# A change to a kernel

A Trainium2 kernel in Tile. Each change is traced through the code before it is run; then its result is given, and at the end why.

## The inputs

From the reference program:

~~~python
kernel_name = 'mk_flamingo_gated_d2_seqx_r4_c6ae40'
~~~

The reference program's inputs, by name, type and shape:

~~~text
x: float32 [16, 128, 512]
ctx_512: float32 [16, 128, 128]
g_xattn: float32 [2]
g_ffn: float32 [2]
L0_xattn_Wq: float32 [2048, 512]
L0_xattn_w_kc_q: float32 [16, 128, 384]
L0_xattn_w_kc_kv: float32 [16, 128, 128]
L0_xattn_W_qr: float32 [16, 384, 64]
L0_xattn_W_kr: float32 [16, 128, 64]
L0_xattn_Wo: float32 [512, 2048]
L0_ffn_Wr: float32 [512, 8]
L0_ffn_br: float32 [8]
L0_ffn_W1: float32 [512, 2048]
L0_ffn_b1: float32 [2048]
L0_ffn_W2: float32 [2048, 512]
L0_ffn_b2: float32 [512]
L0_ffn_A1: float32 [8, 16, 512]
L0_ffn_B1: float32 [8, 2048, 16]
L0_ffn_A2: float32 [8, 16, 2048]
L0_ffn_B2: float32 [8, 512, 16]
L1_xattn_Wq: float32 [512, 512]
L1_xattn_Wkv_expand: float32 [1024, 128]
L1_xattn_Wout: float32 [512, 512]
L1_ffn_U: float32 [8, 512, 64]
L1_ffn_V: float32 [8, 64, 512]
L1_ffn_W1: float32 [512, 512]
L1_ffn_b1: float32 [512]
L1_ffn_W2: float32 [512, 8]
L1_ffn_b2: float32 [8]
~~~

## The kernel

This version passes the check below. Parts that the changes do not touch are left out, as marked.

~~~python
from contextlib import ExitStack
import concourse.bass as bass
import concourse.tile as tile
from concourse import mybir
from concourse.bass import ts
from concourse.masks import make_causal_mask, make_identity
from concourse._compat import with_exitstack
F32 = mybir.dt.float32
AF = mybir.ActivationFunctionType
ALU = mybir.AluOpType
AX = mybir.AxisListType
PSUM = bass.MemoryType.PSUM
P = 128
NB = 16
D = 512
ND = D // P
GB = 4
NG = NB // GB
GT = GB * P
H = 16
NPAIR = H // 2
R = 64
QC = 3
FF = 2048
NF = FF // P
E = 8
ER = 16
LORA_SCALE = 2.0
HD = 32
# ... lines 30 to 32 left out
AHEAD = 2
# ... lines 34 to 37 left out
def kernel_body(
    ctx: ExitStack,
    tc: tile.TileContext,
    x, kvc, g_x, g_f,
    wq, wcqT, wqr, wckv, woT, wkr, sin_t, cos_t,
# ... lines 43 to 46 left out
):
    nc = tc.nc
    const = ctx.enter_context(tc.tile_pool(name="const", bufs=1))
    xp = ctx.enter_context(tc.tile_pool(name="xp", bufs=1))
    wp = ctx.enter_context(tc.tile_pool(name="wp", bufs=1))
    lnp = ctx.enter_context(tc.tile_pool(name="lnp", bufs=2))
    ps_mm = ctx.enter_context(tc.tile_pool(name="ps_mm", bufs=4, space=PSUM))
    ps_tr = ctx.enter_context(tc.tile_pool(name="ps_tr", bufs=2, space=PSUM))
    ps_acc = ctx.enter_context(tc.tile_pool(name="ps_acc", bufs=2, space=PSUM))
    def mm_tile(name):
        return ps_mm.tile([P, 512], F32, tag="mm", name=name)
    def tr_tile(name):
        return ps_tr.tile([P, 512], F32, tag="tr", name=name)
    def acc_tile(name):
        return ps_acc.tile([P, 512], F32, tag="acc", name=name)
    flip = [0]
    def evacuate(dst, src):
        flip[0] ^= 1
        if flip[0]:
            nc.vector.tensor_copy(dst, src)
        else:
            nc.scalar.copy(dst, src)
    ident = const.tile([P, P], F32, name="ident")
    make_identity(nc, ident)
    mv1 = const.tile([P, NB, 2], F32, name="mv1")
    rstd1 = const.tile([P, NB], F32, name="rstd1")
    eps_t = const.tile([P, 1], F32, name="eps_t")
    nc.gpsimd.memset(eps_t, EPS)
# ... lines 75 to 90 stand in the diff
    bias2_sb = const.tile([P, D], F32, name="bias2_sb")
    mw2_sb = const.tile([P, ND, K2], F32, name="mw2_sb")
    mb1_sb = const.tile([P, ND], F32, name="mb1_sb")
    mb2_sb = const.tile([P, K2], F32, name="mb2_sb")
    def layernorm_T(layer, g):
        n = f"{layer}_{g}"
        xnT = lnp.tile([P, ND, GT], F32, tag="xnT", name=f"xnT_{n}", bufs=1)
# ... lines 98 to 104 stand in the diff
        nc.vector.reciprocal(rstd, rstd)
# ... lines 106 to 112 stand in the diff
            for c in range(ND):
                nc.tensor.transpose(tr[:, ts(c, P)], xn[:, ts(c, P)], ident)
            evacuate(xnT[:, :, ts(i, P)], tr.rearrange("p (c t) -> p c t", t=P))
        return xnT
    ordered = [False]
    def matmul(*args, **kw):
        ins = nc.tensor.matmul(*args, **kw)
        if ordered[0]:
            tc.keep_in_program_order(ins)
    def transpose(*args):
        ins = nc.tensor.transpose(*args)
        if ordered[0]:
            tc.keep_in_program_order(ins)
    def send(dst, src):
        ins = nc.sync.dma_start(out=dst, in_=src)
        if ordered[0]:
            tc.keep_in_program_order(ins)
    def residual(b, ps, gate):
        nc.vector.scalar_tensor_tensor(xt[b], ps, gate, xt[b], ALU.mult, ALU.add)
    def exp_normalised(small, src, dst, n):
# ... lines 133 to 137 left out
        for i in range(4):
            nc.scalar.activation(
                dst[:, ts(i, P)], src[:, ts(i, P)], AF.Exp,
                bias=nmx[:, i : i + 1], accum_out=den[:, i : i + 1],
            )
        rden = small.tile([P, 4], F32, tag="rden", name=f"rden_{n}")
        nc.vector.reciprocal(rden, den)
        d3 = dst.rearrange("p (i l) -> p i l", l=P)
        nc.gpsimd.tensor_tensor(
            d3, d3, rden.unsqueeze(2).to_broadcast([P, 4, P]), ALU.mult
# ... lines 148 to 155 stand in the diff
    def measure(g):
        q = Group()
        q.g = g
        q.mv = lnp.tile([P, GB, 2], F32, tag="mv", name=f"mv_f0_{g}")
        for i in range(GB):
            st = lnp.tile([P, 6], F32, tag="st", name=f"st_f0_{g}_{i}")
            nc.vector.bn_stats(st, xt[g * GB + i])
            nc.vector.bn_aggr(q.mv[:, i, :], st)
        q.rstd = lnp.tile([P, GB], F32, tag="rstd", name=f"rstd_f0_{g}")
        nc.scalar.activation(q.rstd, q.mv[:, :, 1], AF.Sqrt, bias=eps_t)
        nc.vector.reciprocal(q.rstd, q.rstd)
        return q
    def blocks(q, xb, behind=None):
        q.xb = xb
        for i in range(GB):
            xn = lnp.tile([P, D], F32, tag="xn", name=f"xn_f0_{q.g}_{i}")
            nc.vector.tensor_scalar(
                xn, xt[q.g * GB + i], q.mv[:, i, 0:1], q.rstd[:, i : i + 1],
                ALU.subtract, ALU.mult,
            )
            turned = nc.vector.transpose(
                xb[:, :, i, :], xn.rearrange("p (c t) -> p c t", t=P)
            )
            if behind is not None:
                tc.add_manual_dep(
                    turned.ins, behind.ins.name,
# ... lines 182 to 185 left out
    def turn_blocks(q):
        q.xnT = lnp.tile([P, ND, GT], F32, tag="xnT", name=f"xnT_f0_{q.g}", bufs=1)
        whole = q.xnT.rearrange("p c (i t) -> p (c i) t", i=GB)
        mine = q.xb.rearrange("p c i t -> p (c i) t")
        for t in range(NK):
            for k in range(NK):
                send(whole[ts(k, BK), :, ts(t, BK)], mine[ts(t, BK), :, ts(k, BK)])
    def route(q):
        g, xnT = q.g, q.xnT
        r_ps = mm_tile(f"r_ps{g}")
        for i in range(GB):
            for c in range(ND):
                matmul(
                    r_ps[:, ts(i, E)], xnT[:, c, ts(i, P)], wr_sb[:, c, :],
                    start=(c == 0), stop=(c == ND - 1),
                )
        def small(name, w=E):
            shape = [P, GB, w] if w > 1 else [P, GB]
            return bp.tile(shape, F32, tag=name, name=f"{name}_{g}")
# ... lines 205 to 207 left out
        nc.vector.tensor_tensor(
            pr, r_ps[:, : GB * E].rearrange("p (i e) -> p i e", e=E),
            br_sb.unsqueeze(1).to_broadcast([P, GB, E]), ALU.add,
# ... lines 211 to 216 left out
        nc.vector.tensor_reduce(tot, pr, AX.X, ALU.add)
        nc.vector.reciprocal(tot, tot)
        nc.vector.tensor_tensor(pr, pr, per_token(tot), ALU.mult)
        w_k = []
        trio = bp.tile([P, 3, GB, E], F32, tag="trio", name=f"trio_{g}")
        for k in range(2):
# ... lines 223 to 226 left out
            nc.vector.tensor_tensor(
                sel, sel, order.unsqueeze(1).to_broadcast([P, GB, E]), ALU.mult
            )
            first = small(f"first{k}", 1)
            nc.vector.tensor_reduce(first, sel, AX.X, ALU.max)
            nc.vector.tensor_tensor(sel, sel, per_token(first), ALU.is_equal)
            if k == 0:
                nc.vector.scalar_tensor_tensor(pr, sel, -4.0, pr, ALU.mult, ALU.add)
            w_k.append(w)
        ratio, q.first, q.both = small("ratio", 1), small("gw0", 1), small("gws", 1)
        nc.vector.reciprocal(ratio, w_k[0])
        nc.vector.tensor_tensor(ratio, ratio, w_k[1], ALU.mult)
        nc.vector.tensor_tensor(q.both, w_k[0], w_k[1], ALU.add)
        nc.vector.tensor_scalar(q.both, q.both, gate_f[0], None, ALU.mult)
        nc.vector.tensor_scalar(q.first, w_k[0], gate_f[0], None, ALU.mult)
        nc.vector.tensor_copy(trio[:, 2], per_token(ratio))
        rows = bp.tile([P, 3 * GB * E], F32, tag="rows", name=f"rows_{g}")
        nc.vector.transpose(rows, trio.rearrange("p w i e -> p (w i e)"))
        q.chosen = wd.tile([3, GB, E, P], F32, name=f"chosen_{g}")
        by_row = q.chosen.rearrange("w i e t -> (i e) w t")
        for t in range(NK):
            send(
                by_row[:, :, ts(t, BK)],
                rows[ts(t, BK)].rearrange("p (w t) -> p w t", w=3),
            )
    def send_chosen(q):
        selT = fh.tile([P, 3, GT], F32, tag="selT", name=f"selT_{q.g}")
        flat = selT.rearrange("p w (i t) -> p (w i) t", i=GB)
        for e in range(E):
            row = q.chosen[:, :, e, :].rearrange("w i t -> (w i) t")
            send(flat[ts(e, ER)], row.partition_broadcast(ER))
        q.selT = [selT[:, w] for w in range(3)]
        q.ratioT = q.selT[2]
    def quarter_tokens(q):
        g, xnT = q.g, q.xnT
        b11, b12 = xnT[:, :2, lo], xnT[:, :2, hi]
        b21, b22 = xnT[:, 2:, lo], xnT[:, 2:, hi]
        sides = fh.tile([P, 4, 2, half], F32, tag="T", name=f"T_{g}")
        t_1, t_2, t_3, t_4 = [sides[:, n] for n in range(4)]
        nc.vector.tensor_tensor(t_1, b12, b11, ALU.subtract)
        nc.vector.tensor_tensor(t_2, b22, t_1, ALU.subtract)
        nc.gpsimd.tensor_tensor(t_3, b22, b12, ALU.subtract)
        nc.vector.tensor_tensor(t_4, b21, t_2, ALU.subtract)
        q.rhs = [b11, b21, t_4, t_1, t_2, t_3, b22]
    with tc.tile_pool(name="a0", bufs=2) as ap, tc.tile_pool(name="a0s", bufs=3) as sp:
        cos_sb = ap.tile([P, P], F32, name="cos_sb", bufs=1)
# ... lines 273 to 279 stand in the diff
            rot = ap.tile([P, GB, P], F32, tag="e", name=f"rot_{g}", bufs=3)
            half = P // 2
            cos_b = cos_sb.unsqueeze(1).to_broadcast([P, GB, P])
            nc.gpsimd.tensor_tensor(kvr, kv, cos_b, ALU.mult)
            for lo, hi in ((0, half), (half, 0)):
                nc.gpsimd.tensor_tensor(
                    rot[:, :, lo : lo + half], kv[:, :, hi : hi + half],
                    sin_sb[:, lo : lo + half].unsqueeze(1).to_broadcast([P, GB, half]),
                    ALU.mult,
                )
            nc.gpsimd.tensor_tensor(
                kvr[:, :, :half], kvr[:, :, :half], rot[:, :, :half], ALU.subtract
            )
            nc.gpsimd.tensor_tensor(
# ... lines 294 to 346 stand in the diff
                wq_p = fp.tile([P, 2, D], F32, tag="wq", name=f"wq_{p}")
                wcq_p = fp.tile([P, 2, QC, P], F32, tag="wcq", name=f"wcq_{p}")
                wqr_p = fp.tile([P, 2, QC, R], F32, tag="wqr", name=f"wqr_{p}")
                hs = slice(2 * p, 2 * p + 2)
                nc.sync.dma_start(
# ... lines 352 to 357 left out
                    out=wq_p,
                    in_=wq[2 * p * P : (2 * p + 2) * P, :].rearrange("(h p) d -> p h d", p=P),
                )
                loaded.append((wq_p, wcq_p, wqr_p))
            load_pair(0)
# ... lines 363 to 370 stand in the diff
            nc.scalar.activation(gates, gates, AF.Tanh)
            def fold_first(p):
                _, wcq_p, wqr_p = loaded[p]
                m_sb = fp.tile([P, 2, R], F32, tag="m", name=f"m_{p}")
                for j in range(2):
# ... lines 376 to 383 left out
            def fold_second(p, m_sb):
                wq_p = loaded[p][0]
                for j in range(2):
# ... lines 387 to 392 left out
                    nc.scalar.copy(
                        fq[:, :, ts(2 * p + j, R)],
# ... lines 395 to 399 left out
            kvr_0 = rope(0, kv_0)
            tr = tr_tile("kvtr_0")
            for i in range(GB):
                nc.tensor.transpose(tr[:, ts(i, P)], kvr_0[:, i, :], ident)
            kvT_0 = ap.tile([P, GT], F32, tag="kvT", name="kvT_0", bufs=1)
            evacuate(kvT_0, tr)
            for p in range(NPAIR):
                m_now = m_next
# ... lines 408 to 443 stand in the diff
            (bias1_sb, f_b1.rearrange("(c p) -> p c", p=P)),
            (bias2_sb, f_b2.partition_broadcast(P)),
            (mw2_sb, m_w2.rearrange("(c p) e -> p c e", p=P)),
            (mb1_sb, m_b1.rearrange("(c p) -> p c", p=P)),
            (mb2_sb, m_b2.partition_broadcast(P)),
        ):
            nc.sync.dma_start(out=t, in_=src)
        def latents(g):
            tr = acc_tile(f"kvtr_{g}")
            for i in range(GB):
                transpose(tr[:, ts(i, P)], roped[g][:, i, :], ident)
            kvT = ap.tile([P, GT], F32, tag="kvT", name=f"kvT_{g}", bufs=1)
# ... lines 456 to 472 stand in the diff
            eTs[b] = rp.tile([P, H, P], F32, tag="eT", name=f"eT_{b}")
            for t in range(4):
                e = ap.tile([P, 4 * P], F32, tag="e", name=f"e_{b}_{t}", bufs=3)
                exp_normalised(sp, scores[t], e, f"a0_{b}_{t}")
                nc.vector.transpose(
                    eb[:, 4 * t : 4 * t + 4, :], e.rearrange("p (n l) -> p n l", l=P)
                )
            ebs[b] = eb
        def carry(b):
            for q in range(NK):
                for k in range(NK):
# ... lines 484 to 490 stand in the diff
                    c_ps, roped[g][0][:, i, :],
# ... lines 492 to 514 stand in the diff
                near, far = ts(u, P), ts(u + NF // 2, P)
                for n, (half, cols) in enumerate(((0, near), (1, near), (1, far), (0, far))):
                    rows = slice(half * 2 * P, (half + 1) * 2 * P)
                    send(q[:, n], f_w1[rows, cols].rearrange("(c p) f -> p c f", p=P))
            else:
                for n in range(2):
                    rows = slice((u - NF // 2 + n * NF // 2) * P, (u - NF // 2 + n * NF // 2 + 1) * P)
                    send(
                        q[:, 2 * n : 2 * n + 2],
                        f_w2[rows].rearrange("p (h c f) -> p h c f", h=2, c=2),
                    )
            sums = op.tile([P, 4, 2, P], F32, tag="wo", name=f"sums_{u}")
            return q, sums
        def sum_quarters(u, q, sums):
            a, b, c, d = [q[:, n] for n in range(4)]
            if u < NF // 2:
                parts = ((d, c, ALU.add), (sums[:, 0], a, ALU.subtract),
                         (a, d, ALU.subtract), (b, sums[:, 1], ALU.subtract))
            else:
                parts = ((b, a, ALU.subtract), (d, sums[:, 0], ALU.subtract),
                         (d, b, ALU.subtract), (c, sums[:, 1], ALU.subtract))
            for n, (x0, x1, what) in enumerate(parts):
                nc.gpsimd.tensor_tensor(sums[:, n], x0, x1, what)
        def keep_quarters(u, q, sums):
            if u < NF // 2:
                send(w1_kept[u][:, :3], q[:, :3])
                send(w1_kept[u][:, 3:], sums)
            else:
                c = u - NF // 2
                flat = sums.rearrange("p n c f -> p n (c f)")
                for n in range(4):
                    send(w2_kept[n][:, c, :], flat[:, n])
        w1_kept = [wd.tile([P, 7, 2, P], F32, name=f"w1_{u}") for u in range(NF // 2)]
        w2_kept = [wd.tile([P, NF // 2, D // 2], F32, name=f"w2_{n}") for n in range(4)]
        quarters = []
        def combine_next():
            t = len(quarters)
            quarters.append(load_quarters(t) if t < NF else None)
            if 1 <= t <= NF:
                sum_quarters(t - 1, *quarters[t - 1])
            if 2 <= t <= NF + 1:
                keep_quarters(t - 2, *quarters[t - 2])
        def load_up(g, m):
            w = ups[g, m] = ring1[:, m % 2, : 7 * 2 * P].rearrange(
                "p (n c f) -> p n c f", n=7, c=2
# ... lines 560 to 593 stand in the diff
                up_pools = ExitStack()
                fh = up_pools.enter_context(tc.tile_pool(name="f0h", bufs=1, side="right"))
                a1_sb = wf.tile([P, ND, E * ER], F32, name="a1_sb")
                b1_sb = wf.tile([P, FF], F32, name="b1_sb")
                a2_sb = wf.tile([P, NF, E * ER], F32, name="a2_sb")
                send(a1_sb, f_a1T.rearrange("(c p) r -> p c r", p=P))
                ring1 = wp.tile([P, 2, FF], F32, tag="w16", name="ring1")
                for m in range(2):
                    load_up(0, m)
                send(b1_sb, f_b1T)
# ... lines 604 to 634 stand in the diff
    b2_sb = fp.tile([P, D], F32, name="b2_sb")
    send(b2_sb, f_b2T)
    akv_sb = wp.tile([P, 2 * D], F32, tag="w4", name="akv_sb")
    send(akv_sb, a_wkvT)
    ring2 = wp.tile([P, 4, NF // 2, D // 2], F32, tag="w32a", name="ring2")
    s3 = ring2[:, 3]
    b2_d = fp.tile([P, D // 2], F32, name="b2_d")
    nc.vector.tensor_tensor(b2_d, b2_sb[:, : D // 2], b2_sb[:, D // 2 :], ALU.subtract)
    downs = []
    def load_down():
        n = len(downs)
        if n == 7 * NG:
            return
        w = ring2[:, n % 3]
        downs.append(w)
        near, far = f_w2[: FF // 2], f_w2[FF // 2 :]
        src = (
            near[:, lo], w2_kept[1], far[:, lo], w2_kept[2], w2_kept[0], far[:, hi],
# ... lines 653 to 656 left out
        send(w, src)
    for _ in range(3):
        load_down()
    def moments1(b):
        st = lnp.tile([P, 6], F32, tag="st", name=f"st_a1_{b}")
        nc.vector.bn_stats(st, xt[b])
        nc.vector.bn_aggr(mv1[:, b, :], st)
# ... lines 664 to 666 left out
    def spread(q):
        g = q.g
        t_ps = tr_tile(f"t_ps{g}")
        for c in range(ND):
            matmul(
                t_ps, a1_sb[:, c, :], q.xnT[:, c, :], start=(c == 0), stop=(c == ND - 1)
            )
        q.t1 = []
        for k in range(2):
            t = fh.tile([P, GT], F32, tag=f"t1_{k}", name=f"t1_{g}_{k}")
            nc.vector.scalar_tensor_tensor(
                t, t_ps, LORA_SCALE, q.selT[k], ALU.mult, ALU.mult
            )
            q.t1.append(t)
    def up_pair(q, m):
        g = q.g
        w = ups.pop((g, m))
        far = m + NF // 2
        bias, bias_f = bias1_sb[:, m : m + 1], bias1_sb[:, far : far + 1]
        ps = [tr_tile(f"hs_ps{g}_{m}_{n}") for n in range(2)]
        ps += [mm_tile(f"ht_ps{g}_{m}_{n}") for n in range(2)]
        def product(bank, cols, n):
            dst = ps[bank][:, cols]
            for c in range(2):
                matmul(dst, w[:, n, c, :], q.rhs[n][:, c, :], start=c == 0, stop=c == 1)
            return dst
# ... lines 693 to 713 left out
    def adapt_pair(q, m, bases):
        g = q.g
        if m == 0:
            q.near = fp.tile([P, NF // 2, 2, half], F32, tag="near", name=f"near_{g}")
            q.far = fp.tile([P, NF // 2, 2, half], F32, tag="far", name=f"far_{g}")
            q.s2 = fp.tile([P, NF // 2, half], F32, tag="s2", name=f"s2_{g}")
# ... lines 720 to 732 left out
        a11, a21, a22 = q.near[:, m, 0], q.near[:, m, 1], q.far[:, m, 1]
# ... lines 734 to 755 left out
    def down(q, n):
# ... lines 757 to 762 left out
        y_ps = (acc_tile if n else mm_tile)(f"fy_ps{g}_{n}")
        for i in range(2):
            dst = y_ps[:, ts(i, half)]
# ... lines 766 to 773 left out
        if n == 2:
            a12 = q.far[:, :, 0]
            nc.gpsimd.tensor_tensor(a12, a12, q.s2, ALU.subtract)
        targets = (
# ... lines 778 to 780 left out
        for i in range(2):
            for h, cols in targets:
                t = 2 * h + i
                dst = xt[g * GB + t][:, cols]
# ... lines 785 to 796 left out
    near = [False]
    def drain(dst, src):
# ... lines 799 to 802 left out
    def turned(layer, b, xn, dst):
        tr = tr_tile(f"xtr_{layer}_{b}")
        for c in range(ND):
            transpose(tr[:, ts(c, P)], xn[:, ts(c, P)], ident)
        drain(dst[:, :, ts(b % GB, P)], tr.rearrange("p (c t) -> p c t", t=P))
    kv, kvT, xa, ks, qs = {}, {}, {}, {}, {}
    def load_latents(g):
        kv[g] = le.tile([P, GB, P], F32, tag="kv", name=f"kv1_{g}", bufs=1)
        send(kv[g], kvc[g * GB : (g + 1) * GB].rearrange("b l d -> l b d"))
    def latents(g):
        tr = tr_tile(f"kv1tr_{g}")
        for i in range(GB):
            transpose(tr[:, ts(i, P)], kv[g][:, i, :], ident)
        kvT[g] = le.tile([P, GT], F32, tag="kvT", name=f"kv1T_{g}")
        drain(kvT[g], tr)
        if g + 1 < NG:
            load_latents(g + 1)
    def keys(g, c):
        k_ps = tr_tile(f"k1_ps{g}_{c}")
        matmul(k_ps, akv_sb[:, ts(c, P)], kvT[g], start=True, stop=True)
        k_c = le.tile([P, GT], F32, tag=f"k{c}", name=f"k1_{g}_{c}", bufs=1)
        drain(k_c, k_ps)
# ... lines 825 to 829 left out
    def standard(xb, g, mv, rstd, layer):
        wide = xb.rearrange("p (c i) t -> p c i t", c=ND)
        for i in range(GB):
            b = g * GB + i
            xn = lnp.tile([P, D], F32, tag="xn", name=f"xn_{layer}_{b}")
# ... lines 835 to 839 left out
        xa[g] = lnp.tile([P, ND, GT], F32, tag="xnT", name=f"xnT_a1_{g}", bufs=1)
        turn_all(xa[g].rearrange("p c (i t) -> p (c i) t", i=GB), xb)
    def queries(g, c):
        q_ps = tr_tile(f"q1_ps{g}_{c}")
# ... lines 844 to 849 left out
        drain(q_c, q_ps)
        qs.setdefault(g, []).append(q_c)
    vs, eTs, ebs, oTs = {}, {}, {}, {}
    def score(b):
        g, i = divmod(b, GB)
        v_ps = tr_tile(f"v1_ps{b}")
        matmul(
            v_ps, kvT[g][:, ts(i, P)], akv_sb[:, D:], start=True, stop=True
        )
        vs[b] = le.tile([P, D], F32, tag="v", name=f"v1_{b}", bufs=AHEAD + 1)
        nc.scalar.copy(vs[b], v_ps)
        scores = [mm_tile(f"s1_ps{b}_{j}") for j in range(4)]
        for jp in range(2):
            for c in range(ND):
                for j in (2 * jp, 2 * jp + 1):
                    rows = slice(j * HD, (j + 1) * HD)
                    matmul(
                        scores[j][:, ts(c, P)],
                        qs[g][c][rows, ts(i, P)], ks[g][c][rows, ts(i, P)],
                        start=True, stop=True,
                    )
        ebs[b] = eb
        for j in range(4):
            e = le.tile([P, 4 * P], F32, tag="e", name=f"e1_{b}_{j}", bufs=4)
            nc.vector.scalar_tensor_tensor(
                e.rearrange("p (c l) -> p c l", l=P),
                scores[j].rearrange("p (c l) -> p c l", l=P),
                scale, causal_b, ALU.mult, ALU.add,
            )
            exp_normalised(ls, e, e, f"a1_{b}_{j}")
            nc.vector.transpose(
                ebs[b][:, 4 * j : 4 * j + 4, :], e.rearrange("p (c l) -> p c l", l=P)
            )
    def carry(b):
        eTs[b] = late[:, 0] if b % 2 else eT_even
        for q in range(NK):
            for k in range(q + 1):
                send(eTs[b][ts(k, BK), :, ts(q, BK)], ebs[b][ts(q, BK), :, ts(k, BK)])
    def values(b):
        o_ps = acc_tile(f"o1_ps{b}")
# ... lines 890 to 899 left out
    def project(b):
        y_ps = acc_tile(f"y1_ps{b}")
        for c in range(ND):
            matmul(
                y_ps, oTs[b][:, ts(c, P)], aqo_sb[:, ND + c, :],
                start=(c == 0), stop=(c == ND - 1),
            )
        residual(b, y_ps, gate_x[1])
        st = lnp.tile([P, 6], F32, tag="st", name=f"st_f1_{b}")
        nc.vector.bn_stats(st, xt[b])
        nc.vector.bn_aggr(mvf[:, b, :], st)
# ... lines 911 to 941 left out
    def shares(g):
# ... lines 943 to 962 left out
        rows = ls.tile([P, GB * K2], F32, tag="rows", name=f"rows_{g}", bufs=1)
# ... lines 964 to 982 left out
    def mixture(b):
        g, i = divmod(b, GB)
        y_ps = acc_tile(f"my_ps{b}")
# ... lines 986 to 1030 left out
    for g in range(NG):
        last = g == NG - 1
        held = None
# ... lines 1034 to 1043 left out
        if last:
            deviations1(slice(0, g * GB))
            aqo_sb = wp.tile([P, 2 * ND, D], F32, tag="w16", name="aqo_sb")
            for n, w in enumerate((a_wqT, a_woT)):
                send(aqo_sb[:, n * ND : (n + 1) * ND, :], w.rearrange("(c p) d -> p c d", p=P))
        else:
# ... lines 1050 to 1052 left out
            turn_blocks(nxt)
        down(q, 0)
        adapt(q, NF // 2 - 1, held)
        bias_out(q)
        second_ranks(q)
        if last:
            break
        for n in range(1, 7):
# ... lines 1061 to 1064 left out
            elif n == 3:
                send_chosen(nxt)
            elif n == 6:
# ... lines 1068 to 1070 left out
    wf_pool.__exit__(None, None, None)
    le = ctx.enter_context(tc.tile_pool(name="l1e", bufs=2, side="right"))
    ls = ctx.enter_context(tc.tile_pool(name="l1s", bufs=3, side="right"))
# ... lines 1074 to 1076 left out
    mvf = ls.tile([P, NB, 2], F32, tag="mvf", name="mvf", bufs=1)
    rstdf = ls.tile([P, NB], F32, tag="rstdf", name="rstdf", bufs=1)
    blocks1 = [
        le.tile([P, H, P], F32, tag=tag, name=f"xb_a1_{g}", bufs=1)
        for g, tag in enumerate(("eb", "eT"))
# ... lines 1082 to 1090 left out
    latents(0)
# ... lines 1092 to 1094 left out
    eb = le.tile([P, H, P], F32, tag="eb", name="eb1", bufs=1)
    eT_even = le.tile([P, H, P], F32, tag="eT", name="eT1", bufs=1)
    nc.gpsimd.memset(eT_even, 0.0)
    score(0)
    for n in range(3, 5):
        down(q, n)
    carry(0)
    score(1)
# ... lines 1103 to 1109 stand in the diff
    nc.gpsimd.memset(late[:, 0], 0.0)
    carry(1)
    for n, w in enumerate((m_w1, m_vT, m_uT)):
        send(mw_sb[:, n * ND : (n + 1) * ND, :], w.rearrange("(c p) d -> p c d", p=P))
    standard(late[:, 1], 2, mv1, rstd1, "a1")
    for s in range(AHEAD, NB + AHEAD):
        b = s - AHEAD
        first, second, third = (0, 18, 14) if s < GB + AHEAD else (14, 28, 20)
        values(b)
        turn = s < NB and s % GB == 0
        if turn:
            latents(s // GB)
        take(s, first)
        if turn:
# ... lines 1124 to 1131 left out
        if s < NB:
            score(s)
            near[0] = True
        take(s + 0.5, second)
        near[0] = False
        project(b)
        take(s + 0.5, third)
        if s == AHEAD:
            for b1 in range(NB - GB, NB):
                moments1(b1)
            deviations1(slice(NB - GB, NB))
        if s == 6:
            standard(late[:, 1], 3, mv1, rstd1, "a1")
        elif s == 3:
# ... lines 1146 to 1148 left out
        if s < NB:
            carry(s)
        store(2)
    owed[0] = 0
    take(NB + AHEAD, 1000)
    ffn_tokens(NG - 1)
    for _, unit in hiddens(NG - 1):
        unit()
    for _, unit in all_ranks(NG - 1):
        unit()
    for g in (NG - 2, NG - 1):
        for _, unit in mixtures(g, 2 * (NG - 1 - g), 4):
# ... lines 1161 to 1166 left out
        np.float32(10000.0), np.arange(0, P, 2, dtype=np.float32) / np.float32(P)
# ... lines 1168 to 1172 left out
def kernel(**inputs):
# ... lines 1174 to 1213 left out
    for name, v in arrays.items():
        v = np.ascontiguousarray(v)
        sent[f"in_{name}"] = v
        aps.append(
            nc.dram_tensor(
# ... lines 1219 to 1221 left out
    aps.append(nc.dram_tensor("out_0", (NB, P, D), F32, kind="ExternalOutput").ap())
# ... lines 1223 to 1226 left out
~~~

## The check

Each version is built for the chip and then run in the instruction-level simulator with its race detector on. The run must end, and the outputs must be finite and agree with the reference within bounds. A version can fail by a data race, a semaphore race, a deadlock, NaN or inf, wrong values, a read of memory that it has not written, or a refusal by the build. The simulator fills memory that was never written with NaN and refuses most reads of bytes that still belong to an earlier tile. Tile gives a tile its slot at its first write; tiles of one tag take their slots in the order in which the code first writes them, while other ready work may be reordered; a deadlock over slots is found when the kernel is built.

## Change 1, to the kernel above

~~~diff
--- before.py
+++ after.py
@@ -75,16 +75,22 @@
     order = const.tile([P, E], F32, name="order")
     for e in range(E):
         nc.gpsimd.memset(order[:, e : e + 1], float(E - e))
-    xt = []
-    for b in range(NB):
-        t = xp.tile([P, D], F32, tag=f"x{b}", name=f"x{b}")
-        xt.append(t)
+    KEPT = NB // 2
+    xs, xt = [None] * NB, [None] * NB
+    def place(n):
+        return (n + KEPT) % NB
+    def room(n):
+        xs[n] = xp.tile([P, D], F32, tag=f"x{n % KEPT}", name=f"x{place(n)}")
+        if n >= KEPT:
+            xt[place(n)] = xs[n]
+    for n in range(KEPT):
+        room(n)
     gates = const.tile([P, 4], F32, name="gates")
     gate_x = [gates[:, i : i + 1] for i in range(2)]
     gate_f = [gates[:, 2 + i : 3 + i] for i in range(2)]
     wkr_sb = wp.tile([P, H * R], F32, tag="w4", name="wkr_sb")
     fq = wp.tile([P, ND, H * R], F32, tag="w16", name="fq")
-    fo = wp.tile([P, H, D], F32, tag="w32a", name="fo")
+    fo_sums = wp.tile([P, 4, NPAIR, D // 2], F32, tag="w32a", name="fo_sums")
     wr_sb = const.tile([P, ND, E], F32, name="wr_sb")
     br_sb = const.tile([P, E], F32, name="br_sb")
     bias1_sb = const.tile([P, NF], F32, name="bias1_sb")
@@ -98,7 +104,7 @@
         mv = lnp.tile([P, GB, 2], F32, tag="mv", name=f"mv_{n}")
         for i in range(GB):
             st = lnp.tile([P, 6], F32, tag="st", name=f"st_{n}_{i}")
-            nc.vector.bn_stats(st, xt[g * GB + i])
+            nc.vector.bn_stats(st, xs[g * GB + i])
             nc.vector.bn_aggr(mv[:, i, :], st)
         rstd = lnp.tile([P, GB], F32, tag="rstd", name=f"rstd_{n}")
         nc.scalar.activation(rstd, mv[:, :, 1], AF.Sqrt, bias=eps_t)
@@ -106,7 +112,7 @@
         for i in range(GB):
             xn = lnp.tile([P, D], F32, tag="xn", name=f"xn_{n}_{i}")
             nc.vector.tensor_scalar(
-                xn, xt[g * GB + i], mv[:, i, 0:1], rstd[:, i : i + 1],
+                xn, xs[g * GB + i], mv[:, i, 0:1], rstd[:, i : i + 1],
                 ALU.subtract, ALU.mult,
             )
             tr = tr_tile(f"xtr_{n}_{i}")
@@ -148,8 +154,7 @@
         )
     half = GT // 2
     lo, hi = slice(0, half), slice(half, GT)
-    bp_pool = tc.tile_pool(name="f0b", bufs=1)
-    bp = bp_pool.__enter__()
+    bp = ctx.enter_context(tc.tile_pool(name="f0b", bufs=1))
     wd = ctx.enter_context(tc.tile_pool(name="wd", bufs=1, space=bass.MemoryType.DRAM))
     class Group:
         pass
@@ -273,7 +278,8 @@
         sin_sb = ap.tile([P, P], F32, name="sin_sb", bufs=1)
         def load_kv(g):
             kv = ap.tile([P, GB, P], F32, tag="kv", name=f"kv_{g}", bufs=1)
-            send(kv, kvc[g * GB : (g + 1) * GB].rearrange("b l d -> l b d"))
+            b = place(g * GB)
+            send(kv, kvc[b : b + GB].rearrange("b l d -> l b d"))
             return kv
         def rope(g, kv):
             kvr = ap.tile([P, GB, P], F32, tag="kvr", name=f"kvr_{g}")
@@ -294,53 +300,66 @@
                 kvr[:, :, half:], kvr[:, :, half:], rot[:, :, half:], ALU.add
             )
             return kvr
-        def key(g, p, kvT):
-            k_ps = tr_tile(f"k_ps{g}_{p}")
-            matmul(k_ps, wkr_sb[:, ts(p, P)], kvT, start=True, stop=True)
-            k_p = ap.tile([P, GT], F32, tag=f"k{p}", name=f"k_{g}_{p}", bufs=1)
-            evacuate(k_p, k_ps)
-            return k_p
-        def query(g, p, xnT):
-            q_ps = tr_tile(f"q_ps{g}_{p}")
+        def key(v, p, kvT, homes):
+            n = kvT.shape[1]
+            k_ps = tr_tile(f"k_ps{v}_{p}")
+            matmul(k_ps[:, :n], wkr_sb[:, ts(p, P)], kvT, start=True, stop=True)
+            for i, home in enumerate(homes):
+                evacuate(home, k_ps[:, ts(i, 2 * P)])
+        def query(v, p, xnT, homes):
+            n = xnT.shape[2]
+            q_ps = tr_tile(f"q_ps{v}_{p}")
             for c in range(ND):
                 matmul(
-                    q_ps, fq[:, c, ts(p, P)], xnT[:, c, :],
+                    q_ps[:, :n], fq[:, c, ts(p, P)], xnT[:, c, :],
                     start=(c == 0), stop=(c == ND - 1),
                 )
-            q_p = ap.tile([P, GT], F32, tag=f"q{p}", name=f"q_{g}_{p}", bufs=1)
-            evacuate(q_p, q_ps)
-            return q_p
+            for i, home in enumerate(homes):
+                evacuate(home, q_ps[:, ts(i, 2 * P)])
+        def homes(what, v):
+            return [
+                ap.tile([P, 2 * P], F32, tag=f"{what}{p}", name=f"{what}_{v}_{p}", bufs=1)
+                for p in range(NPAIR)
+            ]
         normal, xns, turned = {}, {}, {}
-        def deviations(g):
-            mv = lnp.tile([P, GB, 2], F32, tag="mv", name=f"mv_a0_{g}")
-            for i in range(GB):
-                st = lnp.tile([P, 6], F32, tag="st", name=f"st_a0_{g}_{i}")
-                tc.keep_in_program_order(nc.vector.bn_stats(st, xt[g * GB + i]))
+        def deviations(v):
+            mv = lnp.tile([P, 2, 2], F32, tag="mv", name=f"mv_a0_{v}")
+            for i in range(2):
+                st = lnp.tile([P, 6], F32, tag="st", name=f"st_a0_{v}_{i}")
+                tc.keep_in_program_order(nc.vector.bn_stats(st, xs[2 * v + i]))
                 nc.vector.bn_aggr(mv[:, i, :], st)
-            rstd = lnp.tile([P, GB], F32, tag="rstd", name=f"rstd_a0_{g}")
+            rstd = lnp.tile([P, 2], F32, tag="rstd", name=f"rstd_a0_{v}")
             nc.scalar.activation(rstd, mv[:, :, 1], AF.Sqrt, bias=eps_t)
             nc.vector.reciprocal(rstd, rstd)
-            normal[g] = mv, rstd
-        def normalise(g, i):
-            mv, rstd = normal[g]
-            xn = xns[g, i] = lnp.tile([P, D], F32, tag="xn", name=f"xn_a0_{g}_{i}")
-            nc.vector.tensor_scalar(
-                xn, xt[g * GB + i], mv[:, i, 0:1], rstd[:, i : i + 1],
-                ALU.subtract, ALU.mult,
-            )
-        def turn(g, i):
-            xn = xns.pop((g, i))
-            if i == 0:
+            normal[v] = mv, rstd
+        def normalise(v):
+            mv, rstd = normal[v]
+            xns[v] = []
+            for i in range(2):
+                xn = lnp.tile([P, D], F32, tag="xn", name=f"xn_a0_{v}_{i}")
+                nc.vector.tensor_scalar(
+                    xn, xs[2 * v + i], mv[:, i, 0:1], rstd[:, i : i + 1],
+                    ALU.subtract, ALU.mult,
+                )
+                xns[v].append(xn)
+        def turn(v):
+            g, h = divmod(v, 2)
+            if h == 0:
                 turned[g] = lnp.tile([P, ND, GT], F32, tag="xnT", name=f"xnT_a0_{g}", bufs=1)
-            xnT = turned[g]
-            tr = acc_tile(f"xtr_a0_{g}_{i}")
-            for c in range(ND):
-                transpose(tr[:, ts(c, P)], xn[:, ts(c, P)], ident)
-            evacuate(xnT[:, :, ts(i, P)], tr.rearrange("p (c t) -> p c t", t=P))
+            for i, xn in enumerate(xns.pop(v)):
+                tr = acc_tile(f"xtr_a0_{v}_{i}")
+                for c in range(ND):
+                    transpose(tr[:, ts(c, P)], xn[:, ts(c, P)], ident)
+                evacuate(
+                    turned[g][:, :, ts(2 * h + i, P)], tr.rearrange("p (c t) -> p c t", t=P)
+                )
         kvr_0 = kvT_0 = xnT_0 = None
-        k_0, q_0 = [], []
+        k_r, q_r = {0: homes("k", 0)}, {0: homes("q", 0)}
+        for kept, tag in ((k_r, "ca"), (q_r, "cb")):
+            t = ap.tile([P, NPAIR, 2 * P], F32, tag=tag, name=f"{tag}_kq", bufs=1)
+            kept[1] = [t[:, p, :] for p in range(NPAIR)]
         right_pools = ExitStack()
-        op = right_pools.enter_context(tc.tile_pool(name="foldo", bufs=4, side="right"))
+        op = right_pools.enter_context(tc.tile_pool(name="foldo", bufs=3, side="right"))
         with tc.tile_pool(name="fold", bufs=3, side="right") as fp:
             loaded = []
             def load_pair(p):
@@ -363,8 +382,8 @@
             kv_0 = load_kv(0)
             nc.scalar.dma_start(out=cos_sb, in_=cos_t)
             nc.scalar.dma_start(out=sin_sb, in_=sin_t)
-            for b in range(GB):
-                nc.scalar.dma_start(out=xt[b], in_=x[b])
+            for n in range(GB):
+                nc.scalar.dma_start(out=xs[n], in_=x[place(n)])
             nc.scalar.dma_start(out=wkr_sb, in_=wkr)
             nc.scalar.dma_start(out=gates[:, 0:2], in_=g_x.partition_broadcast(P))
             nc.scalar.dma_start(out=gates[:, 2:4], in_=g_f.partition_broadcast(P))
@@ -408,36 +427,43 @@
                 if p + 3 < NPAIR:
                     load_pair(p + 3)
                 if p + 4 == NPAIR:
-                    for b in range(GB, NB):
-                        nc.sync.dma_start(out=xt[b], in_=x[b])
+                    for n in range(GB, KEPT):
+                        nc.sync.dma_start(out=xs[n], in_=x[place(n)])
                 if p + 1 < NPAIR:
                     m_next = fold_first(p + 1)
                 fold_second(p, m_now)
-                k_0.append(key(0, p, kvT_0))
+                key(0, p, kvT_0, [k_r[v][p] for v in range(2)])
                 if p == 0:
                     xnT_0 = layernorm_T("a0", 0)
-                q_0.append(query(0, p, xnT_0))
+                query(0, p, xnT_0, [q_r[v][p] for v in range(2)])
                 if p == NPAIR - 2:
-                    deviations(1)
-                    for i in range(2):
-                        normalise(1, i)
+                    deviations(2)
+                    normalise(2)
         rp = right_pools.enter_context(tc.tile_pool(name="a0r", bufs=2, side="right"))
+        wckv_all = ap.tile([P, H, P], F32, tag="s", name="wckv_all", bufs=1)
+        fo_raw = ap.tile([P, 3, NPAIR, D // 2], F32, name="fo_raw", bufs=1)
         def load_outward(p):
-            wckv_p = ap.tile([P, 4 * P], F32, tag=f"c{p % 4}", name=f"wckv_{p}", bufs=1)
-            wckv_p = wckv_p[:, : 2 * P].rearrange("p (h d) -> p h d", h=2)
-            send(wckv_p, wckv[2 * p : 2 * p + 2].rearrange("h k d -> k h d"))
             wo_p = op.tile([P, 2, D], F32, tag="wo", name=f"wo_{p}")
-            send(
-                wo_p,
-                woT[2 * p * P : (2 * p + 2) * P, :].rearrange("(h p) d -> p h d", p=P),
-            )
-            return wckv_p, wo_p
-        def fold_outward(p, wckv_p, wo_p):
             for j in range(2):
-                o_ps = tr_tile(f"o_ps{p}_{j}")
-                matmul(o_ps, wckv_p[:, j, :], wo_p[:, j, :], start=True, stop=True)
-                evacuate(fo[:, 2 * p + j, :], o_ps)
-        outward = [load_outward(p) for p in range(4)]
+                send(wo_p[:, j, :], woT[(p + 8 * j) * P : (p + 8 * j + 1) * P, :])
+            return wo_p
+        def fold_outward(p, wo_p):
+            near, far = [tr_tile(f"o_ps{p}_{j}") for j in range(2)]
+            for j, o_ps in enumerate((near, far)):
+                matmul(o_ps, wckv_all[:, p + 8 * j, :], wo_p[:, j, :], start=True, stop=True)
+            w11, w21, w22 = [fo_raw[:, n, p, :] for n in range(3)]
+            t_1, t_2, t_3, t_4 = [fo_sums[:, n, p, :] for n in range(4)]
+            nc.scalar.copy(w11, near[:, : D // 2])
+            nc.scalar.copy(
+                fo_raw[:, 1:, p, :], far.rearrange("p (h d) -> p h d", h=2)
+            )
+            w12 = near[:, D // 2 :]
+            nc.vector.tensor_tensor(t_1, w12, w11, ALU.subtract)
+            nc.vector.tensor_tensor(t_3, w22, w12, ALU.subtract)
+            nc.gpsimd.tensor_tensor(t_2, w22, t_1, ALU.subtract)
+            nc.gpsimd.tensor_tensor(t_4, w21, t_2, ALU.subtract)
+        send(wckv_all, wckv.rearrange("h k d -> k h d"))
+        outward = [load_outward(p) for p in range(3)]
         for t, src in (
             (wr_sb, f_wr.rearrange("(c p) e -> p c e", p=P)),
             (br_sb, f_br.partition_broadcast(P)),
@@ -456,17 +482,16 @@
             evacuate(kvT, tr)
             roped[g] = roped[g], kvT
         roped = {0: (kvr_0, kvT_0)}
-        k_r, q_r = {0: k_0}, {0: q_0}
         ebs, eTs, cxs = {}, {}, {}
         def score(b):
-            g, i = divmod(b, GB)
+            v, i = divmod(b, 2)
             scores = [mm_tile(f"s_ps{b}_{t}") for t in range(4)]
             for p in range(NPAIR):
                 for j in range(2):
                     rows = slice(j * R, (j + 1) * R)
                     matmul(
                         scores[p // 4 * 2 + j][:, ts(p % 4, P)],
-                        q_r[g][p][rows, ts(i, P)], k_r[g][p][rows, ts(i, P)],
+                        q_r[v][p][rows, ts(i, P)], k_r[v][p][rows, ts(i, P)],
                         start=True, stop=True,
                     )
             eb = rp.tile([P, H, P], F32, tag="eb", name=f"eb_{b}")
@@ -484,7 +509,8 @@
                     send(eTs[b][ts(k, BK), :, ts(q, BK)], ebs[b][ts(q, BK), :, ts(k, BK)])
         def gather(b):
             g, i = divmod(b, GB)
-            cxs[b] = []
+            tag = ("ca", "cb")[b % 2]
+            cxs[b] = ap.tile([P, 4, 4 * P], F32, tag=tag, name=f"c_{b}", bufs=1)
             for t in range(4):
                 c_ps = tr_tile(f"c_ps{b}_{t}")
                 matmul(
@@ -492,23 +518,52 @@
                     eTs[b][:, 4 * t : 4 * t + 4, :].rearrange("p n q -> p (n q)"),
                     start=True, stop=True,
                 )
-                c_sb = ap.tile([P, 4 * P], F32, tag=f"c{t}", name=f"c_{b}_{t}", bufs=1)
-                evacuate(c_sb, c_ps)
-                cxs[b].append(c_sb)
-        def project(b):
-            y_ps = acc_tile(f"y_ps{b}")
-            for t in range(4):
-                for n in range(4):
-                    h = 8 * (t // 2) + 2 * n + t % 2
-                    matmul(
-                        y_ps, cxs[b][t][:, ts(n, P)], fo[:, h, :],
-                        start=(t == 0 and n == 0), stop=(t == 3 and n == 3),
-                    )
-            residual(b, y_ps, gate_x[0])
-        def keys_and_queries(g, pairs):
-            for p in pairs:
-                k_r[g].append(key(g, p, roped[g][1]))
-                q_r[g].append(query(g, p, turned[g]))
+                evacuate(cxs[b][:, t, :], c_ps)
+        sides = {}
+        def pair_sums(v):
+            even, odd = cxs[2 * v], cxs[2 * v + 1]
+            two = ap.tile([P, 2, 2, 4 * P], F32, tag="s", name=f"s_{v}", bufs=1)
+            s2, s3 = two[:, 0], two[:, 1]
+            a11, a12, a21, a22 = even[:, :2], even[:, 2:], odd[:, :2], odd[:, 2:]
+            nc.vector.tensor_tensor(s3, a11, a21, ALU.subtract)
+            nc.vector.tensor_tensor(a21, a21, a22, ALU.add)
+            nc.gpsimd.tensor_tensor(s2, a21, a11, ALU.subtract)
+            nc.gpsimd.tensor_tensor(a12, a12, s2, ALU.subtract)
+            sides[v] = {1: s2, 3: s3, 4: a21, 5: a12, 6: a22}
+        fo_sides = {
+            0: fo_raw[:, 0], 1: fo_sums[:, 1], 2: fo_raw[:, 1], 3: fo_sums[:, 2],
+            4: fo_sums[:, 0], 5: fo_raw[:, 2], 6: fo_sums[:, 3],
+        }
+        first_half, second_half = slice(0, D // 2), slice(D // 2, D)
+        def project(v, n):
+            if n in (0, 2):
+                a = cxs[2 * v][:, n : n + 2]
+            else:
+                a = sides[v][n]
+            y_ps = acc_tile(f"y_ps{v}_{n}")[:, : D // 2]
+            for m in range(NPAIR):
+                matmul(
+                    y_ps, a[:, m % 2, ts(m // 2, P)], fo_sides[n][:, m, :],
+                    start=(m == 0), stop=(m == NPAIR - 1),
+                )
+            one, two = first_half, second_half
+            targets = (
+                ((0, one), (0, two), (1, one), (1, two)), ((0, two), (1, one), (1, two)),
+                ((0, one),), ((1, one), (1, two)), ((0, two), (1, two)), ((0, two),),
+                ((1, one),),
+            )[n]
+            for i, cols in targets:
+                dst = xs[2 * v + i][:, cols]
+                nc.vector.scalar_tensor_tensor(
+                    dst, y_ps, gate_x[0], dst, ALU.mult, ALU.add
+                )
+        def keys_and_queries(v):
+            g, h = divmod(v, 2)
+            half = slice(2 * h * P, (2 * h + 2) * P)
+            k_r[v], q_r[v] = homes("k", v), homes("q", v)
+            for p in range(NPAIR):
+                key(v, p, roped[g][1][:, half], [k_r[v][p]])
+                query(v, p, turned[g][:, :, half], [q_r[v][p]])
         def load_quarters(u):
             q = op.tile([P, 4, 2, P], F32, tag="wo", name=f"quarters_{u}")
             if u < NF // 2:
@@ -560,34 +615,47 @@
             )
             send(w, w1_kept[m])
         ups = {}
+        xk = [wd.tile([P, D], F32, name=f"xk_{n}") for n in range(KEPT)]
         ordered[0] = True
         score(0)
         for p in range(NPAIR):
-            fold_outward(p, *outward[p])
-            if p + 4 < NPAIR:
-                outward.append(load_outward(p + 4))
+            fold_outward(p, outward[p])
+            if p + 3 < NPAIR:
+                outward.append(load_outward(p + 3))
             if p == 3:
                 kv_next = load_kv(1)
                 score(1)
                 carry(0)
                 roped[1] = rope(1, kv_next)
         latents(1)
-        for i in range(2):
-            turn(1, i)
-            normalise(1, i + 2)
-        for s in range(NB + AHEAD):
-            b = s - AHEAD
-            g = s // GB + 1
-            if b >= 0:
-                gather(b)
-            if g < NG and g > 1 and s % GB == 2:
-                latents(g)
-            if g < NG and s % GB >= 2 and (g > 1 or s == 2):
-                for i in range(2):
-                    turn(g, i + 2 if g == 1 else s % GB * 2 - 4 + i)
-            if AHEAD <= s < NB:
-                score(s)
-            if s == NB + AHEAD - 1:
+        carry(1)
+        last = NB // 2
+        for u in range(1, last + 1):
+            v = u - 1
+            if u + 2 < last and u >= 2:
+                for n in (2 * u + 4, 2 * u + 5):
+                    room(n)
+                    send(xs[n], x[place(n)])
+            if u > 1:
+                gather(2 * v)
+            if u < last:
+                score(2 * u)
+            if u + 1 < last:
+                if u % 2:
+                    if u > 1:
+                        latents((u + 1) // 2)
+                turn(u + 1)
+            if u == 1:
+                keys_and_queries(2)
+                score(3)
+                gather(0)
+            project(v, 0)
+            project(v, 2)
+            if u == last - 1:
+                turn_blocks(first)
+            gather(2 * v + 1)
+            pair_sums(v)
+            if u == last:
                 right_pools.close()
                 wf_pool = tc.tile_pool(name="wf", bufs=1, side="right")
                 wf = wf_pool.__enter__()
@@ -604,31 +672,39 @@
                 send(a2_sb, f_a2T.rearrange("(c p) r -> p c r", p=P))
                 send_chosen(first)
                 quarter_tokens(first)
-            if s == NB - 3:
-                turn_blocks(first)
-            if b >= 0:
-                project(b)
-            if 0 < s < NB:
-                carry(s)
-            for _ in range(0 if s < AHEAD else 2 if s % GB < 2 else 1):
+            project(v, 6)
+            if u < last:
+                carry(2 * u)
+                if u > 1:
+                    score(2 * u + 1)
+            for n in (3, 4, 1, 5):
+                project(v, n)
+            if u < last:
+                carry(2 * u + 1)
+            if v < KEPT // 2:
+                for n in (2 * v, 2 * v + 1):
+                    send(xk[n], xs[n])
+            for _ in range(3 if u < last - 1 else 0):
                 combine_next()
-            if g < NG and (g > 1 or s % GB == 3):
-                if s % GB in (1, 2):
-                    if s % GB == 1:
-                        roped[g] = rope(g, kv_next)
-                        deviations(g)
-                    for i in range(2):
-                        normalise(g, s % GB * 2 - 2 + i)
-                elif s % GB == 0:
-                    kv_next = load_kv(g)
-                elif s % GB == 3:
-                    k_r[g], q_r[g] = [], []
-                    keys_and_queries(g, range(NPAIR))
-            if s == NB - 4:
+            if u % 2 == 0 and u + 2 < last:
+                roped[u // 2 + 1] = rope(u // 2 + 1, kv_next)
+            elif u + 3 < last:
+                kv_next = load_kv((u + 3) // 2)
+            if u + 2 < last:
+                deviations(u + 2)
+                normalise(u + 2)
+            if 1 < u and u + 1 < last:
+                keys_and_queries(u + 1)
+            if u == last - 2:
                 first = measure(0)
                 blocks(first, wp.tile([P, ND, GB, P], F32, tag="w16", name="xb_f0_0"))
-            elif s == NB - 2:
+            elif u == last - 1:
                 route(first)
+    xq = ctx.enter_context(tc.tile_pool(name="xq", bufs=1))
+    for n in range(KEPT):
+        b = place(n)
+        xt[b] = xq.tile([P, D], F32, name=f"x{b}")
+        send(xt[b], xk[n])
     fp_pool = tc.tile_pool(name="f0", bufs=1)
     fp = fp_pool.__enter__()
     tp = up_pools.enter_context(tc.tile_pool(name="f0t", bufs=8, side="right"))
@@ -1103,7 +1179,6 @@
     for n in range(5, 7):
         down(q, n)
     fp_pool.__exit__(None, None, None)
-    bp_pool.__exit__(None, None, None)
     ap = ctx.enter_context(tc.tile_pool(name="l1", bufs=2))
     mw_sb = ap.tile([P, 3 * ND, D], F32, name="mw_sb", bufs=1)
     late = wp.tile([P, 4, H, P], F32, tag="w32a", name="late")
~~~

### Trace

1. Hunks in order.
- x tiles: 8 tags `x{n % 8}` in `xp`; `xs[n]` holds block `place(n)`; `fo` becomes `fo_sums` (tag `w32a`).
- `layernorm_T` reads `xs`.
- `bp` lives to the end of the kernel.
- `load_kv` starts at `place(g * GB)`.
- `key`/`query` write 256-column homes `k{p}`, `q{p}`; pair 1 goes to tags `ca`, `cb`; `deviations`, `normalise`, `turn` work per pair; pool `foldo` goes from `bufs=4` to `bufs=3`.
- First loads go to `xs[0..7]`.
- `wckv_all` (tag `s`), `fo_raw`, a new `fold_outward`, three `wo` tiles ahead.
- `score` indexes by pair.
- `gather` writes `ca`/`cb`; `pair_sums`; seven-product `project`.
- New loop u = 1..8; `xk` in DRAM; three `combine_next()` per trip for u = 1..6.
- Pool `xq` reloads `xt[8..15]`; the exit of `bp_pool` is removed.

2. Slots of x. Does `room(n)` wait on something later? At u=2, `xs[8]`, `xs[9]` need `x0`, `x1`; `send(xk[n], xs[n])` for v=0 stands at the end of u=1. At u=5, `xs[14]`, `xs[15]` need the slots of `xs[6]`, `xs[7]`, stored at u=4 (v=3). `deviations(u + 2)` reads `xs[2u+4]`, `xs[2u+5]`, loaded at the head of that trip; for u=1 these are `xs[6]`, `xs[7]` from the fold loop. `measure(0)` at u=6 reads `xt[0..3]` = `xs[8..11]`, finished by v=4 and v=5, the latter earlier in u=6. Every read has its writer before it.

3. Homes. `k{p}`/`q{p}` of v=0 are read by `score(0)`, `score(1)`; `keys_and_queries(2)` rewrites them at u=1, after both. `ca`/`cb` hold pair 1 for `score(2)`, `score(3)`; `gather(0)` takes `ca` after `score(3)`, and `gather(1)` takes `cb` later. At u=2, `score(4)`, `score(5)` precede `keys_and_queries(3)`; at u=6 `keys_and_queries(7)` serves `score(14)`, `score(15)` of u=7. Tag `xnT`: `turn(4)` at u=3 follows the queries of v=3 at the end of u=2; `turn_blocks(first)` at u=7 follows those of v=7. Tag `s`: `s_0` follows the last `fold_outward`.

4. `eb` and `eT`, two slots each. `eb_3` needs `carry(1)`, issued before the loop. `eT_2` is first written by `carry(2)`, after `gather(0)`; `carry(5)` follows `gather(3)`. `right_pools.close()` at u=8 follows `gather(15)`. No cycle forms here.

5. Arithmetic. The old head map 8(t//2)+2n+t%2 gives, for `a[:, m % 2, ts(m // 2, P)]`, head m in the first half and 8+m in the second, matching `p + 8 * j`. With T1=B12−B11, T2=B22−T1, T3=B22−B12, T4=B21−T2, S1=A21+A22, S2=S1−A11, S3=A11−A21, S4=A12−S2, the targets give C11=P0+P2, C12=P0+S2T2+S1T1+S4B22, C21=P0+S2T2+S3T3+A22T4, C22=P0+S2T2+S3T3+S1T1. These are the four blocks of AB. `project(v, 2)` reads A12 before `pair_sums` overwrites it, and `s3` reads A21 before the add in place.

6. Operands. `t_1` and `t_3` on VectorE each take one PSUM input, `w12`; the Trainium skill, PSUM — Partial Sum Buffer, allows at most one. The GpSimd lines read `fo_raw`, `fo_sums`, `cxs`, `two`, all SBUF. `near` is read by ScalarE and VectorE in one tile, which Tile serializes by bank.

7. Tag `wo`, first users. `wo_0..2` fill three slots; `load_outward(p + 3)` is written after `fold_outward(p)`, whose matmuls free `wo_p`. This part runs with three slots.

8. Tag `wo`, second users. `load_quarters` allocates `q` and `sums` from the same pool: `op.tile([P, 4, 2, P], F32, tag="wo", ...)` twice. The calls number 3 × 6 (u=1..6) = 18 = NF+2, so the count is right. Do three slots carry the pipeline? The three calls at u=1:
- t=0: `send` writes `quarters_0`, slot one.
- t=1: `send` writes `quarters_1`, slot two; `sum_quarters(0)` first writes `sums_0`, slot three.
- t=2: `load_quarters(2)` needs a slot for `quarters_2`; then come `sum_quarters(1)` and `keep_quarters(0)`.
`quarters_0` is last read by `send(w1_kept[u][:, :3], q[:, :3])` and `sums_0` by `send(w1_kept[u][:, 3:], sums)`, both in `keep_quarters(0)`. `quarters_1` is freed only by `keep_quarters(1)` at t=3, and that needs `sums_1`, which also lacks a slot and is first written after `quarters_2`.

9. Can `keep_quarters(0)` move ahead of the load? Both go through `send` on `nc.sync`, and `ordered[0] = True` is set before the loop, so each carries `tc.keep_in_program_order(ins)`. The Trainium skill does not say how that call is built; read by its name and use, it holds the stores of t=2 behind the loads of t=2. The load of `quarters_2` waits for a slot, all three slots wait for stores, and the stores stand behind the load. With four slots `quarters_2` took the fourth, `keep_quarters(0)` ran, and `sums_1` on GpSimd took a freed slot; at t=3 the live tiles were `quarters_1`, `sums_1`, `quarters_2`, again leaving one. The drop to three removes that slot, and the wait is circular on every schedule.

10. Space in the attention phase. Growth per partition: `xp` −16384, `fo_raw` +24576, homes −16384, `ca`/`cb` +8192, `s` +8192, `foldo` −4096, net +4096 bytes. With tiles padded to 32 bytes: `xp` 16384, `wp` 53248, `lnp` 12480, `a0` 80896, `foldo` 12288, `a0r` 32768, sum 208064. The printed `const` tiles without the `K2` ones add 3104, printed `bp` tiles about 1150, `a0s` about 290, near 212600. The Trainium skill, SBUF — State Buffer, gives about 208 KiB usable, about 212800 bytes. `K2` and some small tiles are in lines left out, so the total cannot be closed; the printed part fits by some 200 bytes.

11. Later phases. `xp` plus `xq` equal the old 32 KiB. The `xq` tiles have distinct names, as the `w1_kept` tiles do, and each is written from `xk[n]` before use. `fp` opens above `xq` and closes before `l1` opens. `bp` adds about 1 KiB beside `l1`, whose tiles are partly left out.

12. Weighing. The slot cycle of steps 8 and 9 on tag `wo` is met at the third `combine_next()` of u=1, whatever the schedule, and a deadlock over slots is found when the kernel is built. A refusal for space is possible and could come earlier, but the printed lines do not exceed the limit. No value or race fault was found in steps 2 to 6. The forecast is a deadlock reported by the build.

Verdict before the run: it deadlocks (chance of passing: 7 in 100).

### Result

The version deadlocked.

~~~text
DeadlockException: Deadlock detected!
Tile quarters_2_1288 (needed by I-1289, InstDMACopy from kernel.py::133) is waiting for a slot of tag 'wo' of pool 'foldo' (bufs=3); all of that tag's slots are held by quarters_0_1272, quarters_1_1278, sums_0_1277.
If the tiles on a line above must be live at the same time, raise bufs= for their tag or give some of them another tag.
  line 1298, in kernel: with tile.TileContext(nc) as tc:
~~~

## Trying a fix

Steps 8 and 9 found it: I-1289, the load into quarters_2_1288, wants a fourth 'wo' slot while quarters_0_1272, quarters_1_1278 and sums_0_1277 hold all of bufs=3. The stores that free two of them stand behind it in `combine_next`; they have to come first.

~~~diff
--- before.py
+++ after.py
@@ -605,9 +605,9 @@
         def combine_next():
             t = len(quarters)
+            if 2 <= t <= NF + 1:
+                keep_quarters(t - 2, *quarters[t - 2])
             quarters.append(load_quarters(t) if t < NF else None)
             if 1 <= t <= NF:
                 sum_quarters(t - 1, *quarters[t - 1])
-            if 2 <= t <= NF + 1:
-                keep_quarters(t - 2, *quarters[t - 2])
         def load_up(g, m):
             w = ups[g, m] = ring1[:, m % 2, : 7 * 2 * P].rearrange(
~~~

At t=2 the stores free quarters_0 and sums_0; quarters_2 and sums_1 take those slots beside quarters_1. Each later call repeats this with three live tiles, and the 18 calls still finish every store. `foldo` stays at three slots, so space is unchanged. The order asks nothing of a later tile. What remains is a fault the deadlock hid: the tight space of step 10, or a race or value fault in left-out lines. Chance of passing: 80 in 100.

The patched version passed the check.

The pass confirms that the slot wait is gone and that no second fault stood behind it in the check; the patched version was not run on a chip. The patch cures the fault. "Each later call repeats this with three live tiles" fails at t=16, with two, and t=17, with none. It gives up queuing a load ahead of the older stores; `bufs=4` on `foldo` would cost 4096 bytes where step 10 leaves some 200.

## Why change 1 failed

The deciding rule comes from the code and the message: a load held ahead of the stores that free its slot needs one slot more, so four `wo` tiles are live at once. The same `combine_next` stands in the passing kernel, where `bufs=4` supplied the fourth slot. The message does not name the edge that holds the stores back; it is likely `tc.keep_in_program_order(ins)`. The build stops.

On a chip. The build stops while the instructions are being ordered, so no program exists and nothing reaches a chip.

The trace in hindsight. Steps 8 and 9 decided it, and the count of 18 calls holds.

Step 9 rested on a guess, reading `keep_in_program_order` by its name; the deadlock and the cure by reordering agree with it, though neither names that edge. Step 10's sums 208064 and 3104 recount correctly; steps 10 and 11 rested on left-out lines. The space refusal they left open is settled: the patched version has the same pools and builds. Its pass also agrees with steps 2 to 7 in the simulator.

To carry over. When a change lowers `bufs` on a pool, list every tile drawn from that tag, later users included, and count the peak of live tiles in the order in which loads and freeing stores are held. A load that is held in order ahead of the store that frees its slot needs one slot more; where nothing holds that order, the store may go first.
